# A change to a kernel

A Trainium2 kernel in Tile for eight cores. Each change is traced through the code before it is run; then its result is given, and at the end why.

## The inputs

From the reference program:

~~~python
kernel_name = 'mk_prb_d1_jaxref_r4_6976b7'
~~~

The reference program's inputs, by name, type and shape, before any split over the cores:

~~~text
L0_attn_x: bfloat16 [4, 2048, 256]
L0_attn_Wq: bfloat16 [256, 1024]
L0_attn_Wk: bfloat16 [256, 1024]
L0_attn_Wv: bfloat16 [256, 512]
L0_attn_conv_q: bfloat16 [1024, 4]
L0_attn_conv_k: bfloat16 [1024, 4]
L0_attn_conv_v: bfloat16 [512, 4]
L0_attn_Wb: bfloat16 [256, 8]
L0_attn_Wa: bfloat16 [256, 8]
L0_attn_A_log: bfloat16 [8]
L0_attn_dt_bias: bfloat16 [8]
L0_attn_Wg: bfloat16 [256, 512]
L0_attn_norm_w: bfloat16 [64]
L0_attn_Wo: bfloat16 [512, 256]
L0_ffn_Wg: bfloat16 [256, 8]
L0_ffn_W1: bfloat16 [8, 256, 512]
L0_ffn_b1: bfloat16 [8, 512]
L0_ffn_W2: bfloat16 [8, 512, 256]
L0_ffn_b2: bfloat16 [8, 256]
~~~

## The kernel

This version passes the check below.

~~~python
import concourse.bass as bass
import concourse.tile as tile
from concourse import mybir
from concourse.kernels.custom_comms.mesh import tile_mesh_allgather_device
F32 = mybir.dt.float32
BF16 = mybir.dt.bfloat16
F16 = mybir.dt.float16
I32 = mybir.dt.int32
AF = mybir.ActivationFunctionType
OP = mybir.AluOpType
AX = mybir.AxisListType
P = 128
NT = 16
NG = 4
H = 4
DV = 64
E = 4
NE = 8
OWN = 8
NS = 23
LEVELS = (2, 4, 8, 16, 32, 64)
def input_shard_spec():
    b = ("core_a", "core_b")
    return {
        "L0_attn_x": (b, None, None),
        "L0_attn_Wq": (None, "hbm"),
        "L0_attn_Wk": (None, "hbm"),
        "L0_attn_Wv": (None, "hbm"),
        "L0_attn_conv_q": ("hbm", None),
        "L0_attn_conv_k": ("hbm", None),
        "L0_attn_conv_v": ("hbm", None),
        "L0_attn_Wb": (None, "hbm"),
        "L0_attn_Wa": (None, "hbm"),
        "L0_attn_A_log": ("hbm",),
        "L0_attn_dt_bias": ("hbm",),
        "L0_attn_Wg": (None, "hbm"),
        "L0_attn_Wo": ("hbm", None),
    }
def bc(ap, axis, n):
    a = ap.unsqueeze(axis)
    shape = list(a.shape)
    shape[axis] = n
    return a.to_broadcast(shape)
def kernel(tc, ins, outs):
    nc = tc.nc
    ins = {k: v[tuple(slice(None) for _ in v.shape)] for k, v in ins.items()}
    out = outs[0]
    V, S, G, PE = nc.vector, nc.scalar, nc.gpsimd, nc.tensor
    x_d = ins["L0_attn_x"]
    pid = V.partition_id()
    own0 = V.snap((pid % 2) * OWN)
    half0 = V.snap(pid % 2)
    from contextlib import ExitStack
    with ExitStack() as st:
        cst = st.enter_context(tc.sbuf_pool(name="cst", bufs=1))
        wk = st.enter_context(tc.sbuf_pool(name="wk", bufs=2))
        ps = st.enter_context(tc.psum_pool(name="ps", bufs=1))
        late = st.enter_context(tc.sbuf_pool(name="late", bufs=1))
        wsrc_cm = tc.sbuf_pool(name="wsrc", bufs=1)
        wsrc = wsrc_cm.__enter__()
        setup_cm = tc.sbuf_pool(name="setup", bufs=1)
        su = setup_cm.__enter__()
        def psum(tag, shape, dt=F32, bufs=2):
            return ps.tile(shape, dt, name=tag, tag=tag, bufs=bufs)
        x2 = cst.tile([P, 2, NT, 256], BF16, name="x2", tag="x2")
        x_sb, xn_all = x2[:, 0], x2[:, 1]
        xr = x_d[0].rearrange("(n p) d -> p n d", p=P)
        for g in range(NG):
            (nc.sync if g % 2 == 0 else nc.scalar).dma_start(
                out=x_sb[:, 4 * g:4 * g + 4, :], in_=xr[:, 4 * g:4 * g + 4, :])
        wsm = cst.tile([P, 2, 16], BF16, name="wsm")
        for i, (nm, c0, c1) in enumerate((("L0_ffn_Wg", 0, 8), ("L0_attn_Wb", 8, 12), ("L0_attn_Wa", 12, 16))):
            nc.sync.dma_start(out=wsm[:, :, c0:c1], in_=ins[nm].rearrange("(k p) c -> p k c", p=P))
        alog = cst.tile([P, H], BF16, name="alog")
        nc.sync.dma_start(out=alog[:], in_=ins["L0_attn_A_log"].partition_broadcast(P))
        dtb = cst.tile([P, H], BF16, name="dtb")
        nc.sync.dma_start(out=dtb[:], in_=ins["L0_attn_dt_bias"].partition_broadcast(P))
        cw = cst.tile([P, 2, H, 4], BF16, name="cw")
        wkq = cst.tile([P, 2, 2, 512], BF16, name="wkq")
        for w, nm in enumerate("kq"):
            nc.scalar.dma_start(out=cw[:, w], in_=ins["L0_attn_conv_" + nm].rearrange("(h p) j -> p h j", p=P))
            nc.scalar.dma_start(out=wkq[:, w], in_=ins["L0_attn_W" + nm].rearrange("(k p) c -> p k c", p=P))
        wrawv = wsrc.tile([P, 2, 256], BF16, name="wrawv")
        cwbv = wsrc.tile([P, 256, 4], BF16, name="cwbv")
        nc.scalar.dma_start(out=wrawv[:], in_=ins["L0_attn_Wv"].rearrange("(k p) c -> p k c", p=P))
        nc.scalar.dma_start(out=cwbv[:], in_=ins["L0_attn_conv_v"].partition_broadcast(P))
        b1 = cst.tile([P, 512], BF16, name="b1")
        V.memset(b1[:], 0.0)
        nc.sync.dma_start(out=b1[0:NE, :], in_=ins["L0_ffn_b1"])
        dram = st.enter_context(tc.tile_pool(name="dram", bufs=1, space=bass.MemoryType.DRAM))
        xn_d = dram.tile([OWN * P, 256], BF16, name="xn_d")
        y_d = dram.tile([NS * P, 256], BF16, name="y_d")
        wg = cst.tile([P, 2, 256], BF16, name="wg")
        nc.sync.dma_start(out=wg[:], in_=ins["L0_attn_Wg"].rearrange("(k p) c -> p k c", p=P))
        wo_raw = su.tile([P, 2, 256], BF16, name="wo_raw")
        nc.sync.dma_start(out=wo_raw[:], in_=ins["L0_attn_Wo"].rearrange("(k p) c -> p k c", p=P))
        nw = cst.tile([P, 1], BF16, name="nw")
        for r in range(2):
            nc.sync.dma_start(out=nw[64 * r:64 * r + 64, :], in_=ins["L0_attn_norm_w"].unsqueeze(1))
        b2 = cst.tile([P, 256], BF16, name="b2")
        V.memset(b2[:], 0.0)
        nc.sync.dma_start(out=b2[0:NE, :], in_=ins["L0_ffn_b2"])
        i32f = cst.tile([P, P], F32, name="i32f")
        G.memset(i32f[:], 0.0)
        G.affine_select(out=i32f[:], in_=i32f[:], compare_op=OP.not_equal, fill=1.0, base=0,
                        pattern=[[-1, P]], channel_multiplier=1)
        ib = cst.tile([P, P], BF16, name="ib")
        G.tensor_copy(ib[:], i32f[:])
        ih = cst.tile([P, P], F16, name="ih")
        G.tensor_copy(ih[:], i32f[:])
        u128 = cst.tile([P, P], F32, name="u128")
        G.memset(u128[:], 1.0)
        G.affine_select(out=u128[:], in_=u128[:], compare_op=OP.is_ge, fill=0.0, base=0,
                        pattern=[[1, P]], channel_multiplier=-1)
        ones32 = cst.tile([P, P], F32, name="ones32")
        G.memset(ones32[:], 1.0)
        onesb = cst.tile([P, P], BF16, name="onesb")
        G.memset(onesb[:], 1.0)
        rev8 = cst.tile([P, 8], F32, name="rev8")
        for e in range(8):
            G.memset(rev8[:, e:e + 1], 8.0 - e)
        negm = cst.tile([P, P], BF16, name="negm")
        G.memset(negm[:], 0.0)
        G.affine_select(out=negm[:], in_=negm[:], compare_op=OP.is_ge, fill=-1e30, base=0,
                        pattern=[[1, P]], channel_multiplier=-1)
        us = cst.tile([P, P], BF16, name="us")
        G.memset(us[:], 1.0)
        G.affine_select(out=us[:], in_=us[:], compare_op=OP.is_ge, fill=0.0, base=-1,
                        pattern=[[1, P]], channel_multiplier=-1)
        iok = cst.tile([P, NS], F32, name="iok")
        G.iota(iok[:], pattern=[[1, NS]], base=0, channel_multiplier=0, allow_small_or_imprecise_dtypes=True)
        ior = cst.tile([P, P], F32, name="ior")
        G.iota(ior[:], pattern=[[1, P]], base=0, channel_multiplier=0, allow_small_or_imprecise_dtypes=True)
        iot = cst.tile([P, OWN], F32, name="iot")
        G.iota(iot[:], pattern=[[P, OWN]], base=0, channel_multiplier=1, allow_small_or_imprecise_dtypes=True)
        iop = cst.tile([P, 1], F32, name="iop")
        G.iota(iop[:], pattern=[[0, 1]], base=0, channel_multiplier=1, allow_small_or_imprecise_dtypes=True)
        alt = cst.tile([P, 3], F32, name="alt")
        G.memset(alt[:], 1.0)
        G.memset(alt[:, 1:2], 0.0)
        sel = cst.tile([96, 32], BF16, name="sel")
        G.tensor_tensor(sel[:], ib[0:96, 0:32], ib[0:96, 32:64], OP.add)
        G.tensor_tensor(sel[:], sel[:], ib[0:96, 64:96], OP.add)
        dg = cst.tile([P, 2, H, 4, P], BF16, name="dg")
        for w in range(2):
            G.tensor_tensor(dg[:, w].rearrange("p h j c -> p (h j) c"), bc(ib[:], 1, 16),
                            bc(cw[:, w].rearrange("p h j -> p (h j)"), 2, P), OP.mult)
        wfv = cst.tile([P, 2, 4, 256], BF16, name="wfv")
        for k in range(2):
            for j in range(4):
                G.tensor_tensor(wfv[:, k, j, :], wrawv[:, k, :], cwbv[:, :, j], OP.mult)
        def rsqrt(pool, xin, shape, tagp, iters=3):
            it = pool.tile(shape, I32, name=tagp + "i", tag=tagp + "i")
            y = pool.tile(shape, F32, name=tagp + "y", tag=tagp + "y")
            t = pool.tile(shape, F32, name=tagp + "t", tag=tagp + "t")
            V.tensor_scalar(it[:], xin.bitcast(I32), 1, None, OP.logical_shift_right)
            V.tensor_scalar(y[:].bitcast(I32), it[:], -1.0, float(0x5F3759DF), OP.mult, OP.add)
            for _ in range(iters):
                V.tensor_tensor(t[:], y[:], y[:], OP.mult)
                V.scalar_tensor_tensor(t[:], xin, -0.5, t[:], OP.mult, OP.mult)
                V.scalar_tensor_tensor(y[:], t[:], 1.5, y[:], OP.add, OP.mult)
            return y
        mv = cst.tile([P, NT, 2], F32, name="mv")
        xnT = cst.tile([P, 2, 3 + NT * P], BF16, name="xnT")
        G.memset(xnT[:, :, 0:3], 0.0)
        sm_ps = psum("pA", [P, NT, 16])
        for t in range(NT):
            bs = wk.tile([P, 6], F32, name="bs", bufs=4)
            V.bn_stats(bs[:], x_sb[:, t, :])
            V.bn_aggr(mv[:, t, :], bs[:])
        ve = su.tile([P, NT], F32, name="ve")
        V.tensor_scalar(ve[:], mv[:, :, 1], 1e-5, None, OP.add)
        rstd = rsqrt(cst, ve[:], [P, NT], "ln")
        nmr = su.tile([P, NT], F32, name="nmr")
        V.scalar_tensor_tensor(nmr[:], mv[:, :, 0], -1.0, rstd[:], OP.mult, OP.mult)
        for g in range(NG):
            xT = su.tile([P, 2, 512], BF16, name="xT", bufs=3)
            for k in range(2):
                pt = psum("pB", [P, 512], BF16)
                for i in range(4):
                    t = 4 * g + i
                    PE.transpose(pt[:, i * P:(i + 1) * P], x_sb[:, t, k * P:(k + 1) * P], ib[:])
                S.activation(xT[:, k, :], pt[:], AF.Copy)
            for i in range(4):
                t = 4 * g + i
                for k in range(2):
                    PE.matmul(sm_ps[:, t, :], xT[:, k, i * P:(i + 1) * P], wsm[:, k, :], start=(k == 0), stop=(k == 1))
        cs_ps = psum("pB", [P, 16])
        for k in range(2):
            PE.matmul(cs_ps[:], onesb[:], wsm[:, k, :], start=(k == 0), stop=(k == 1))
        csum = cst.tile([P, 16], F32, name="csum")
        V.tensor_copy(csum[:], cs_ps[:])
        z = cst.tile([P, NT, 16], F32, name="z")
        tmp = su.tile([P, NT, 16], F32, name="ztmp")
        V.tensor_tensor(tmp[:], bc(mv[:, :, 0], 2, 16), bc(csum[:], 1, NT), OP.mult)
        V.tensor_tensor(z[:], sm_ps[:], tmp[:], OP.subtract)
        V.tensor_tensor(z[:], z[:], bc(rstd[:], 2, 16), OP.mult)
        for g in range(NG):
            xns = []
            for i in range(4):
                t = 4 * g + i
                xn = xn_all[:, t, :]
                if i % 2 == 0:
                    V.tensor_scalar(xn, x_sb[:, t, :], mv[:, t, 0:1], rstd[:, t:t + 1], OP.subtract, OP.mult)
                else:
                    S.activation(xn, x_sb[:, t, :], AF.Identity, bias=nmr[:, t:t + 1], scale=rstd[:, t:t + 1])
                xns.append(xn)
            for k in range(2):
                pt = psum("pC", [P, 512], BF16, bufs=3)
                for i in range(4):
                    PE.transpose(pt[:, i * P:(i + 1) * P], xn_all[:, 4 * g + i, k * P:(k + 1) * P], ib[:])
                dst = xnT[:, k, 3 + g * 512:3 + (g + 1) * 512]
                if k == 0:
                    V.tensor_copy(dst, pt[:])
                else:
                    S.activation(dst, pt[:], AF.Copy)
        xo = late.tile([P, OWN, 256], BF16, name="xo", tag="kq", bufs=3)
        V.tensor_copy(xo[:], xn_all[:, bass.ds(own0, OWN), :])
        nc.sync.dma_start(out=xn_d[:].rearrange("(n p) d -> p n d", p=P), in_=xo[:])
        gate_acts = []
        def sm(name, shape=None, pool=None):
            return (pool or su).tile(shape or [P, NT, H], F32, name=name)
        ab = sm("ab")
        V.scalar_tensor_tensor(ab[:], z[:, :, 8:12], -1.0, z[:, :, 8:12], OP.mult, OP.min)
        eb = sm("eb")
        S.activation(eb[:], ab[:], AF.Exp)
        nb = sm("nb")
        V.scalar_tensor_tensor(nb[:], z[:, :, 8:12], 0.0, eb[:], OP.is_ge, OP.max)
        V.tensor_scalar(eb[:], eb[:], 1.0, None, OP.add)
        V.reciprocal(eb[:], eb[:])
        beta = cst.tile([P, NT, H], F32, name="beta")
        V.tensor_tensor(beta[:], nb[:], eb[:], OP.mult)
        u = sm("u")
        V.tensor_tensor(u[:], z[:, :, 12:16], bc(dtb[:], 1, NT), OP.add)
        au = sm("au")
        V.scalar_tensor_tensor(au[:], u[:], -1.0, u[:], OP.mult, OP.min)
        yy = sm("yy")
        S.activation(yy[:], au[:], AF.Exp)
        ea = sm("ea", [P, H])
        S.activation(ea[:], alog[:], AF.Exp)
        ww = sm("ww")
        V.tensor_scalar(ww[:], yy[:], 1.0, None, OP.add)
        ln = sm("ln")
        gate_acts.append(S.activation(ln[:], ww[:], AF.Ln))
        wm = sm("wm")
        V.tensor_scalar(wm[:], ww[:], -1.0, None, OP.add)
        isz = sm("isz")
        V.tensor_scalar(isz[:], wm[:], 0.0, None, OP.is_equal)
        V.tensor_tensor(wm[:], wm[:], isz[:], OP.add)
        V.tensor_tensor(ln[:], ln[:], isz[:], OP.add)
        V.reciprocal(wm[:], wm[:])
        V.tensor_tensor(ln[:], ln[:], wm[:], OP.mult)
        V.tensor_tensor(ln[:], ln[:], yy[:], OP.mult)
        V.scalar_tensor_tensor(ln[:], u[:], 0.0, ln[:], OP.max, OP.add)
        gg = cst.tile([P, NT, H], F32, name="gg")
        V.scalar_tensor_tensor(gg[:], ln[:], -1.0, bc(ea[:], 1, NT), OP.mult, OP.mult)
        ggf = gg[:].rearrange("p n h -> p (n h)")
        gc_ps = psum("pB", [P, 64])
        PE.matmul(gc_ps[:], u128[:], ggf, start=True, stop=True)
        gcum = cst.tile([P, 64], F32, name="gcum")
        V.tensor_copy(gcum[:], gc_ps[:])
        ngc = cst.tile([P, 64], F32, name="ngc")
        V.tensor_scalar(ngc[:], gcum[:], -1.0, None, OP.mult)
        l = su.tile([P, OWN, NE], F32, name="l")
        V.tensor_copy(l[:], z[:, bass.ds(own0, OWN), 0:NE])
        def first_onehot(lv, tagp):
            m = sm(tagp + "m", [P, OWN])
            V.tensor_reduce(m[:], lv, AX.X, OP.max)
            eq = sm(tagp + "eq", [P, OWN, NE])
            V.tensor_tensor(eq[:], lv, bc(m[:], 2, NE), OP.is_equal)
            V.tensor_tensor(eq[:], eq[:], bc(rev8[:], 1, OWN), OP.mult)
            mx = sm(tagp + "mx", [P, OWN])
            V.tensor_reduce(mx[:], eq[:], AX.X, OP.max)
            V.tensor_tensor(eq[:], eq[:], bc(mx[:], 2, NE), OP.is_equal)
            return m, eq
        ma, oh1 = first_onehot(l[:], "r1")
        l2 = sm("l2", [P, OWN, NE])
        V.scalar_tensor_tensor(l2[:], oh1[:], -1e30, l[:], OP.mult, OP.add)
        mb, oh2 = first_onehot(l2[:], "r2")
        apad = su.tile([P, 2 * OWN, NE], BF16, name="apad")
        G.memset(apad[:, 0:OWN, :], 0.0)
        V.tensor_tensor(apad[:, OWN:, :], oh1[:], oh2[:], OP.add)
        rk_ps = psum("pB", [P, OWN, NE])
        PE.matmul(rk_ps[:], us[:], apad[:, OWN:, :], start=True, stop=False)
        for sh in range(1, OWN):
            PE.matmul(rk_ps[:], onesb[:], apad[:, OWN - sh:2 * OWN - sh, :], start=False, stop=(sh == OWN - 1))
        ct_ps = psum("pB", [P, NE])
        for n in range(OWN):
            PE.matmul(ct_ps[:], onesb[:], apad[:, OWN + n, :], start=(n == 0), stop=(n == OWN - 1))
        cti = su.tile([P, NE], I32, name="cti")
        V.tensor_scalar(cti[:], ct_ps[:], 127.0, None, OP.add)
        V.tensor_scalar(cti[:], cti[:], 7, None, OP.logical_shift_right)
        pre = [su.tile([P, 2 * NE], F32, name="pre%d" % i) for i in range(4)]
        for t in pre:
            G.memset(t[:, 0:NE], 0.0)
        V.tensor_copy(pre[0][:, NE:], cti[:])
        for i, sh in enumerate((1, 2, 4)):
            V.tensor_tensor(pre[i + 1][:, NE:], pre[i][:, NE:], pre[i][:, NE - sh:2 * NE - sh], OP.add)
        ends_ = pre[3][:, NE:]
        base = pre[3][:, NE - 1:2 * NE - 1]
        slot = sm("slot", [P, OWN, NE])
        V.scalar_tensor_tensor(slot[:], bc(base, 1, OWN), float(P), rk_ps[:], OP.mult, OP.add)
        idx = []
        slf = su.tile([P, 2, OWN], F32, name="slf")
        for i, oh in enumerate((oh1, oh2)):
            V.tensor_tensor(oh[:], oh[:], slot[:], OP.mult)
            V.tensor_reduce(slf[:, i, :], oh[:], AX.X, OP.add)
        sli = cst.tile([P, 2, OWN], mybir.dt.uint32, name="sli")
        V.tensor_copy(sli[:], slf[:])
        row = su.tile([P, 2 * OWN], mybir.dt.uint32, name="row")
        til = su.tile([P, 2 * OWN], mybir.dt.uint32, name="til")
        slv = sli[:].rearrange("p i n -> p (i n)")
        V.tensor_scalar(row[:], slv, P - 1, None, OP.bitwise_and)
        V.tensor_scalar(til[:], slv, 7, None, OP.logical_shift_right)
        rowf = su.tile([P, 2 * OWN], F32, name="rowf")
        V.tensor_copy(rowf[:], row[:])
        tilf = su.tile([P, 2, OWN], F32, name="tilf")
        V.tensor_copy(tilf[:].rearrange("p i n -> p (i n)"), til[:])
        ohp = su.tile([P, 2 * OWN, P], F16, name="ohp")
        V.tensor_tensor(ohp[:], bc(rowf[:], 2, P), bc(ior[:], 1, 2 * OWN), OP.is_equal)
        ohk = su.tile([P, 2, OWN, NS], F16, name="ohk")
        for i in range(2):
            V.tensor_tensor(ohk[:, i], bc(tilf[:, i], 2, NS), bc(iok[:], 1, OWN), OP.is_equal)
            V.tensor_tensor(ohk[:, i], ohk[:, i], bc(iot[:], 2, NS), OP.mult)
        tk_ps = psum("pB", [P, NS])
        for x in range(2 * OWN):
            PE.matmul(tk_ps[:], ohp[:, x, :], ohk[:, x // OWN, x % OWN, :], start=(x == 0), stop=(x == 2 * OWN - 1))
        tok = cst.tile([P, NS], mybir.dt.uint32, name="tok")
        V.tensor_copy(tok[:], tk_ps[:])
        cmp_ = su.tile([P, NS, NE], F32, name="cmp_")
        V.tensor_tensor(cmp_[:], bc(ends_, 1, NS), bc(iok[:], 2, NE), OP.is_le)
        eidf = su.tile([P, NS], F32, name="eidf")
        V.tensor_reduce(eidf[:], cmp_[:], AX.X, OP.add)
        V.tensor_scalar(eidf[:], eidf[:], float(NE - 1), None, OP.min)
        eid = cst.tile([1, NS], I32, name="eid")
        V.tensor_copy(eid[:], eidf[0:1, :])
        eoh = cst.tile([P, NS], BF16, name="eoh")
        V.tensor_scalar(eoh[:], eidf[:], iop[:], None, OP.is_equal)
        own = cst.tile([P, 2], F32, name="own")
        V.tensor_copy(own[:], alt[:, bass.ds(half0, 2)])
        F = cst.tile([P, OWN, 256], BF16, name="F")
        V.tensor_copy(F[:], x_sb[:, bass.ds(own0, OWN), :])
        lm = cst.tile([P, len(LEVELS), 64], F32, name="lm")
        G.memset(lm[:], -1.0)
        for li, s in enumerate(LEVELS):
            v = lm[:, li, :].rearrange("p (m c) -> p m c", c=s)
            G.affine_select(out=v, in_=v, compare_op=OP.is_ge, fill=0.0, base=0,
                            pattern=[[-2 * s, 64 // s], [0, s]], channel_multiplier=1)
            G.affine_select(out=v, in_=v, compare_op=OP.is_ge, fill=0.0, base=s - 1,
                            pattern=[[2 * s, 64 // s], [0, s]], channel_multiplier=-1)
            G.affine_select(out=v, in_=v, compare_op=OP.not_equal, fill=1.0, base=-s,
                            pattern=[[-2 * s, 64 // s], [-1, s]], channel_multiplier=1)
        m1f = su.tile([P, 64, 2], F32, name="m1f")
        G.memset(m1f[:], 0.0)
        G.affine_select(out=m1f[:, :, 0:1], in_=m1f[:, :, 0:1], compare_op=OP.not_equal, fill=-1.0, base=-1,
                        pattern=[[-2, 64], [0, 1]], channel_multiplier=1)
        G.affine_select(out=m1f[:], in_=m1f[:], compare_op=OP.not_equal, fill=1.0, base=0,
                        pattern=[[-2, 64], [-1, 2]], channel_multiplier=1)
        m1 = cst.tile([P, P], F16, name="m1")
        G.tensor_copy(m1[:], m1f[:].rearrange("p a b -> p (a b)"))
        wo = cst.tile([P, 2, 256], BF16, name="wo")
        nwf = cst.tile([P, 1], F32, name="nwf")
        V.tensor_copy(nwf[:], nw[:])
        V.tensor_scalar(wo[:], wo_raw[:], nwf[:], None, OP.mult)
        NP = NT // 2
        d_phase = [True]
        pairs = {}
        S0 = wk.tile([P, H, DV], F32, name="Sd")
        G.memset(S0[:], 0.0)
        Sb0 = wk.tile([P, H, DV], BF16, name="Sb")
        G.memset(Sb0[:], 0.0)
        state = {"Sd": S0, "Sb": Sb0}
        silu_after = list(gate_acts)
        silus = []
        def silu(out_, in_):
            with ExitStack() as es:
                for a in silu_after:
                    es.enter_context(tc.issue_after(a.ins))
                silus.append(S.activation(out_, in_, AF.Silu))
        def proj_steps(p):
            d = pairs.setdefault(p, {})
            t0 = p * 256
            steps = []
            def alloc():
                d["kq"] = late.tile([P, H, 2, 256], BF16, name="kq", tag="kq", bufs=3)
                d["vg"] = late.tile([P, 2, 2, 256], BF16, name="vg", bufs=5)
                d["sq"] = late.tile([P, H, 2, 256], BF16, name="sq", bufs=1)
            def qk(h):
                def f():
                    if h == 0:
                        alloc()
                        pT = d["pT"] = late.tile([P, H, 2, 259], BF16, name="pT", bufs=2)
                        if p == 0:
                            G.memset(pT[:, :, :, 0:3], 0.0)
                        else:
                            G.tensor_copy(pT[:, :, :, 0:3], pairs[p - 1]["pT"][:, :, :, 256:259])
                    pT = d["pT"]
                    pp = psum("pA", [P, 2, 256])
                    for w in range(2):
                        for k in range(2):
                            PE.matmul(pp[:, w, :], wkq[:, w, k, h * P:(h + 1) * P],
                                      xnT[:, k, t0 + 3:t0 + 259], start=(k == 0), stop=(k == 1))
                    S.activation(pT[:, h, :, 3:259], pp[:], AF.Copy)
                return f
            def cv_(h):
                def f():
                    pT = d["pT"]
                    cp = psum("pA", [P, 2, 256])
                    for w in range(2):
                        for j in range(4):
                            PE.matmul(cp[:, w, :], dg[:, w, h, j, :], pT[:, h, w, j:j + 256],
                                      start=(j == 0), stop=(j == 3))
                    silu(d["kq"][:, h], cp[:])
                    if h % 2 == 0:
                        V.tensor_tensor(d["sq"][:, h], d["kq"][:, h], d["kq"][:, h], OP.mult)
                    else:
                        S.activation(d["sq"][:, h], d["kq"][:, h], AF.Square)
                return f
            def vgs(i):
                def f():
                    a0 = t0 + i * P
                    pp = psum("pA", [P, 2, 256])
                    n = 0
                    for k in range(2):
                        for j in range(4):
                            PE.matmul(pp[:, 0, :], xnT[:, k, a0 + j:a0 + j + P], wfv[:, k, j, :],
                                      start=(n == 0), stop=(n == 7))
                            n += 1
                    for k in range(2):
                        PE.matmul(pp[:, 1, :], xnT[:, k, a0 + 3:a0 + 3 + P], wg[:, k, :], start=(k == 0), stop=(k == 1))
                    silu(d["vg"][:, i], pp[:])
                return f
            def norms():
                sl = slice(2 * p, 2 * p + 2)
                ss_ps = psum("pB", [P, 2, H, 2])
                for h in range(H):
                    for i in range(2):
                        for w in range(2):
                            PE.matmul(ss_ps[:, i, h, w:w + 1], d["sq"][:, h, w, i * P:(i + 1) * P], onesb[:, 0:1],
                                      start=True, stop=True)
                ss = wk.tile([P, 2, H, 2], F32, name="ss")
                V.tensor_scalar(ss[:], ss_ps[:], 1e-6, None, OP.add)
                rn = rsqrt(wk, ss[:], [P, 2, H, 2], "rn", 2)
                rk = rn[:, :, :, 0]
                d["rkc"] = wk.tile([P, 2, H], F32, name="rkc", bufs=3)
                V.tensor_copy(d["rkc"][:], rk)
                d["bk"] = wk.tile([P, 2, H], F32, name="bk", bufs=3)
                V.tensor_tensor(d["bk"][:], rk, beta[:, sl, :], OP.mult)
                d["nbe"] = wk.tile([P, 2, H], F32, name="nbe", bufs=4)
                V.scalar_tensor_tensor(d["nbe"][:], d["bk"][:], -1.0, eG[:, sl, :], OP.mult, OP.mult)
                d["rkd"] = wk.tile([P, 2, H], F32, name="rkd", bufs=4)
                V.tensor_tensor(d["rkd"][:], rk, eD[:, sl, :], OP.mult)
                d["sq_"] = wk.tile([P, 2, H], F32, name="sq_", bufs=6)
                V.tensor_scalar(d["sq_"][:], rn[:, :, :, 1], float(128 ** -0.5), None, OP.mult)
                d["sqq"] = wk.tile([P, 2, H], F32, name="sqq", bufs=6)
                V.scalar_tensor_tensor(d["sqq"][:], d["sq_"][:], 1.0 / 64, d["sq_"][:], OP.mult, OP.mult)
                d["cv"] = late.tile([P, 2, H, DV], BF16, name="cv", bufs=3)
                V.tensor_tensor(d["cv"][:], d["vg"][:, :, 0, :].rearrange("p n (h d) -> p n h d", h=H),
                                bc(beta[:, sl, :], 3, DV), OP.mult)
            steps += [qk(0), qk(1), cv_(0), cv_(1), qk(2), qk(3), cv_(2), cv_(3), vgs(0), vgs(1)]
            steps.append(norms)
            return steps
        def gram_steps(p):
            d = pairs[p]
            def start():
                kp = psum("pB", [P, 2, H, P], BF16)
                for i in range(2):
                    for h in range(H):
                        PE.transpose(kp[:, i, h, :], d["kq"][:, h, 0, i * P:(i + 1) * P], ib[:])
                d["kt"] = late.tile([P, 2, H, P], BF16, name="kt", bufs=3)
                S.activation(d["kt"][:], kp[:], AF.Copy)
                d["mp"] = late.tile([P, 2, H, 2, P], F16, name="mp", tag="mp", bufs=3)
                d["M"] = late.tile([P, 2, H, P], F16, name="M", bufs=2)
                d["T"] = late.tile([P, 2, H, P], F16, name="T", bufs=2)
                d["Vt"] = late.tile([P, 2, H, P], F16, name="Vt", bufs=3)
            def gram(i, hh):
                def f():
                    cs = slice(i * P, (i + 1) * P)
                    gp = psum("pC", [P, 2, 2, P], bufs=3)
                    for h2 in range(2):
                        h = 2 * hh + h2
                        PE.matmul(gp[:, h2], d["kq"][:, h, 0, cs], d["kq"][:, h, :, cs], start=True, stop=True)
                    for h2 in range(2):
                        h = 2 * hh + h2
                        V.scalar_tensor_tensor(d["mp"][:, i, h], gp[:, h2], d["rkc"][:, i, h:h + 1],
                                               bc(D[:, 2 * p + i, h, :], 1, 2), OP.mult, OP.mult)
                return f
            def nstep(i):
                def f():
                    ap_ = psum("pC", [P, H, P], bufs=3)
                    for h in range(H):
                        PE.matmul(ap_[:, h, :], d["mp"][:, i, h, 0, :], ih[:], start=True, stop=True)
                    M, T = d["M"], d["T"]
                    V.tensor_tensor(M[:, i], ap_[:], bc(d["bk"][:, i, :], 2, P), OP.mult)
                    G.affine_select(out=M[:, i], in_=M[:, i], compare_op=OP.not_equal, fill=1.0, base=0,
                                    pattern=[[0, H], [-1, P]], channel_multiplier=1)
                    V.tensor_tensor(T[:, i], M[:, i], bc(m1[:], 1, H), OP.mult)
                return f
            def vstep(i):
                def f():
                    vp = psum("pC", [P, H, P], bufs=3)
                    for h in range(H):
                        PE.matmul(vp[:, h, :], d["T"][:, i, h, :], ih[:], start=True, stop=True)
                    S.activation(d["Vt"][:, i], vp[:], AF.Copy)
                return f
            return [start] + [gram(i, hh) for i in range(2) for hh in range(2)] + \
                [nstep(0), nstep(1), vstep(0), vstep(1)]
        def inv_steps(p, i0=0, ni=2):
            d = pairs[p]
            steps = []
            def lv(ap, s):
                return ap.rearrange("p (m r c) -> p m r c", r=2, c=s)
            nx = ni * H
            c = {}
            def ystep(li, s):
                def f():
                    yp = psum("pC", [P, nx, 64], bufs=3)
                    for x in range(nx):
                        i, h = i0 + x // H, x % H
                        PE.matmul(yp[:, x, :].rearrange("p (m c) -> p m c", c=s), d["M"][:, i, h, :],
                                  lv(d["Vt"][:, i, h, :], s)[:, :, 1, :], start=True, stop=True)
                    c["Y"] = wk.tile([P, nx, 64], F16, name="Y%d" % ni)
                    V.tensor_tensor(c["Y"][:], yp[:], bc(lm[:, li, :], 1, nx), OP.mult)
                return f
            def wstep(li, s):
                def f():
                    wp = psum("pC", [P, nx, 64], bufs=3)
                    for x in range(nx):
                        i, h = i0 + x // H, x % H
                        PE.matmul(wp[:, x, :], d["T"][:, i, h, :], c["Y"][:, x, :], start=True, stop=True)
                    odd = d["Vt"][:, i0:i0 + ni].rearrange("p i h (m r c) -> p (i h m) r c", r=2, c=s)[:, :, 1, :]
                    S.activation(odd, wp[:].rearrange("p x (m c) -> p (x m) c", c=s), AF.Copy)
                return f
            def tstep(li, s):
                def f():
                    tp = psum("pC", [P, nx, 64], bufs=3)
                    for x in range(nx):
                        i, h = i0 + x // H, x % H
                        PE.matmul(tp[:, x, :].rearrange("p (m c) -> p m c", c=s), d["Vt"][:, i, h, :],
                                  lv(ih[:], s)[:, :, 0, :], start=True, stop=True)
                    ev = d["T"][:, i0:i0 + ni].rearrange("p i h (m r c) -> p (i h m) r c", r=2, c=s)[:, :, 0, :]
                    tv = tp[:].rearrange("p x (m c) -> p (x m) c", c=s)
                    S.activation(ev, tv, AF.Copy)
                return f
            for li, s in enumerate(LEVELS):
                steps.append(ystep(li, s))
                steps.append(wstep(li, s))
                if s < 64:
                    steps.append(tstep(li, s))
            return steps
        def chain_steps(p):
            d = pairs[p]
            steps = []
            def one(i):
                n = 2 * p + i
                cs = slice(i * P, (i + 1) * P)
                c = {}
                def s1():
                    if i == 0:
                        d["o4"] = late2.tile([P, 2, H, DV], F32, name="o4", bufs=4)
                    kqp = psum("pD", [P, 2, H, DV], bufs=1)
                    for w in range(2):
                        for h in range(H):
                            PE.matmul(kqp[:, w, h, :], d["kq"][:, h, w, cs], state["Sb"][:, h, :], start=True, stop=True)
                    rt = wk.tile([P, H, DV], F32, name="rt", bufs=1)
                    V.tensor_tensor(rt[:], kqp[:, 0], bc(d["nbe"][:, i, :], 2, DV), OP.mult)
                    c["R"] = wk.tile([P, H, DV], BF16, name="R")
                    V.tensor_tensor(c["R"][:], rt[:], d["cv"][:, i], OP.add)
                    c["oq"] = wk.tile([P, H, DV], F32, name="oq", bufs=1)
                    V.tensor_tensor(c["oq"][:], kqp[:, 1], bc(eG[:, n, :], 2, DV), OP.mult)
                def s2():
                    up = psum("pD", [P, H, DV], bufs=1)
                    for h in range(H):
                        PE.matmul(up[:, h, :], d["Vt"][:, i, h, :], c["R"][:, h, :], start=True, stop=True)
                    if n < NT - 1:
                        c["U2"] = wk.tile([P, H, DV], BF16, name="U2")
                        V.tensor_tensor(c["U2"][:], up[:], bc(d["rkd"][:, i, :], 2, DV), OP.mult)
                    c["U"] = wk.tile([P, H, DV], BF16, name="U")
                    S.activation(c["U"][:], up[:], AF.Copy)
                def s3():
                    so = psum("pD", [P, 2, H, DV], bufs=1)
                    if n < NT - 1:
                        for h in range(H):
                            PE.matmul(so[:, 0, h, :], d["kt"][:, i, h, :], c["U2"][:, h, :], start=True, stop=True)
                        Sb = wk.tile([P, H, DV], BF16, name="Sb")
                        V.tensor_tensor(Sb[:], so[:, 0], state["Sd"][:], OP.add)
                        if n < NT - 2:
                            S32 = wk.tile([P, H, DV], F32, name="S32")
                            V.tensor_tensor(S32[:], so[:, 0], state["Sd"][:], OP.add)
                            Sd = wk.tile([P, H, DV], F32, name="Sd")
                            G.tensor_tensor(Sd[:], S32[:], bc(dec[:, n + 1, :], 2, DV), OP.mult)
                            state["Sd"] = Sd
                        state["Sb"] = Sb
                    for h in range(H):
                        PE.matmul(so[:, 1, h, :], d["mp"][:, i, h, 1, :], c["U"][:, h, :], start=True, stop=True)
                    V.tensor_tensor(d["o4"][:, i], c["oq"][:], so[:, 1], OP.add)
                return [s1, s2, s3]
            return [one(0), one(1)]
        def out_steps(p, i0=0, ni=2):
            d = pairs[p]
            c = {}
            last = ni == 1
            def o1():
                o4 = d["o4"][:, i0:i0 + ni].rearrange("p n h d -> p (n h) d")
                eng = V if last else G
                o2 = late2.tile([P, ni * H, DV], F32, name="o2")
                eng.tensor_tensor(o2[:], o4, o4, OP.mult)
                gt = late2.tile([P, ni * H, DV], F32, name="gt", bufs=1)
                G.tensor_tensor(gt[:].rearrange("p (n h) d -> p n (h d)", n=ni),
                                d["o4"][:, i0:i0 + ni].rearrange("p n h d -> p n (h d)"), d["vg"][:, i0:i0 + ni, 1, :], OP.mult)
                os_ = wk.tile([P, ni * H], F32, name="os_")
                V.tensor_reduce(os_[:], o2[:], AX.X, OP.add)
                sqf = d["sq_"][:, i0:i0 + ni].rearrange("p n h -> p (n h)")
                va = wk.tile([P, ni * H], F32, name="va")
                V.tensor_tensor(va[:], d["sqq"][:, i0:i0 + ni].rearrange("p n h -> p (n h)"), os_[:], OP.mult)
                V.tensor_scalar(va[:], va[:], 1e-5, None, OP.add)
                yv = rsqrt(wk, va[:], [P, ni * H], "on", 2)
                fv = wk.tile([P, ni * H], F32, name="fv")
                V.tensor_tensor(fv[:], yv[:], sqf, OP.mult)
                c["og"] = late2.tile([P, ni, 256], BF16, name="og", bufs=2)
                V.tensor_tensor(c["og"][:].rearrange("p n (h d) -> p (n h) d", h=H), gt[:], bc(fv[:], 2, DV), OP.mult)
            def o2_():
                pt = psum("pB", [P, ni, 2, P], BF16)
                for i in range(ni):
                    for k in range(2):
                        PE.transpose(pt[:, i, k, :], c["og"][:, i, k * P:(k + 1) * P], ib[:])
                ot = late2.tile([P, ni, 2, P], BF16, name="ot", bufs=2)
                S.activation(ot[:], pt[:], AF.Copy)
                if i0 == 0:
                    d["part"] = late2.tile([P, 2, 256], BF16, name="part", bufs=2)
                part = d["part"]
                pp = psum("pB", [P, ni, 256])
                for i in range(ni):
                    n = 2 * p + i0 + i
                    for k in range(2):
                        PE.matmul(pp[:, i, :], ot[:, i, k, :], wo[:, k, :], start=(k == 0), stop=(k == 1))
                o = (2 * p + i0) % OWN
                V.scalar_tensor_tensor(part[:, i0:i0 + ni, :], F[:, o:o + ni, :], own[:, p // 4:p // 4 + 1], pp[:],
                                       OP.mult, OP.add)
            def exch():
                if last:
                    every = late.tile([P, 8, 256], BF16, name="everyl", tag="mp", bufs=3)
                else:
                    every = late2.tile([P, 8, 512], BF16, name="every")
                tile_mesh_allgather_device(tc, every[:], d["part"][:, i0:i0 + ni].rearrange("p n d -> p (n d)"),
                                           "R p f -> S p R f", replica_groups=[list(range(8))])
                n0 = 2 * p + i0
                for b in range(4):
                    res = late2.tile([P, ni, 256], BF16, name="res", bufs=3)
                    eng = V if p >= NP - 2 else G
                    eng.tensor_tensor(res[:].rearrange("p n d -> p (n d)"), every[:, 2 * b, :], every[:, 2 * b + 1, :], OP.add)
                    q = nc.scalar if last and b >= 2 else nc.sync
                    q.dma_start(out=out[b].rearrange("(n p) d -> p n d", p=P)[:, n0:n0 + ni, :], in_=res[:])
            return [o1, o2_, exch]
        def ffn_steps():
            steps = []
            xgs = {}
            ys = {}
            def load(q):
                def f():
                    nk = min(4, NS - 4 * q)
                    xg = late.tile([P, 4, 256], BF16, name="xg", bufs=2)
                    for i in range(nk):
                        G.indirect_dma_start(xg[:, i, :], None, xn_d[:],
                                             bass.IndirectOffsetOnAxis(ap=tok[:, 4 * q + i:4 * q + i + 1], axis=0))
                    pt = psum("pB", [P, 4, 2, P], BF16)
                    for i in range(nk):
                        for k in range(2):
                            PE.transpose(pt[:, i, k, :], xg[:, i, k * P:(k + 1) * P], ib[:])
                    xgs[q] = late.tile([P, 4, 2, P], BF16, name="xgT", bufs=2)
                    if d_phase[0]:
                        V.tensor_copy(xgs[q][:, 0:nk], pt[:, 0:nk])
                    else:
                        S.activation(xgs[q][:, 0:nk], pt[:, 0:nk], AF.Copy)
                return f
            def tile_(k):
                def f():
                    xt = xgs[k // 4][:, k % 4]
                    e = nc.sync.value_load(eid[0:1, k:k + 1], min_val=0, max_val=NE - 1)
                    w1 = late.tile([P, 2, 512], BF16, name="w1", bufs=4)
                    nc.sync.dma_start(out=w1[:], in_=ins["L0_ffn_W1"][bass.ds(e, 1)].rearrange("e (k p) c -> p (e k) c", p=P))
                    w2 = late.tile([P, 4, 256], BF16, name="w2", bufs=4)
                    nc.sync.dma_start(out=w2[:], in_=ins["L0_ffn_W2"][bass.ds(e, 1)].rearrange("e (k p) c -> p (e k) c", p=P))
                    oh = eoh[:, k:k + 1].to_broadcast([P, P])
                    hp = psum("pA", [P, 4, P])
                    for m in range(4):
                        for kc in range(2):
                            PE.matmul(hp[:, m, :], w1[:, kc, m * P:(m + 1) * P], xt[:, kc, :],
                                      start=(kc == 0), stop=False)
                        PE.matmul(hp[:, m, :], b1[:, m * P:(m + 1) * P], oh, start=False, stop=True)
                    hT = late.tile([P, 4, P], BF16, name="hT", bufs=3)
                    if d_phase[0]:
                        V.tensor_scalar(hT[:], hp[:], 0.0, None, OP.max)
                    else:
                        S.activation(hT[:], hp[:], AF.Relu)
                    if k % 2 == 0:
                        ys[k // 2] = (psum("pB", [P, 2, 256]), late.tile([P, 2, 256], BF16, name="ysb", bufs=2))
                    yp, ysb = ys[k // 2]
                    for m in range(4):
                        PE.matmul(yp[:, k % 2, :], hT[:, m, :], w2[:, m, :], start=(m == 0), stop=False)
                    PE.matmul(yp[:, k % 2, :], oh, b2[:], start=False, stop=True)
                    if k % 2 == 1 or k == NS - 1:
                        n_ = k % 2 + 1
                        if d_phase[0]:
                            V.tensor_copy(ysb[:, 0:n_], yp[:, 0:n_])
                        else:
                            S.activation(ysb[:, 0:n_], yp[:, 0:n_], AF.Copy)
                        r0 = (k - k % 2) * P
                        nc.sync.dma_start(out=y_d[r0:r0 + n_ * P, :].rearrange("(k p) d -> p k d", p=P), in_=ysb[:, 0:n_])
                return f
            def comb(n):
                def f():
                    acc = late.tile([P, 256], F32, name="acc", bufs=1)
                    for i, w in enumerate((sc1, sc2)):
                        src, dst = (F[:, n, :], acc[:]) if i == 0 else (acc[:], F[:, n, :])
                        yg = late.tile([P, 256], BF16, name="yg", bufs=4)
                        G.indirect_dma_start(yg[:], None, y_d[:], bass.IndirectOffsetOnAxis(ap=sli[:, i, n:n + 1], axis=0))
                        V.scalar_tensor_tensor(dst, yg[:], w[:, n:n + 1], src, OP.mult, OP.add)
                return f
            for k in range(NS):
                if k % 4 == 0:
                    steps.append(load(k // 4))
                steps.append(tile_(k))
            return steps, [comb(n) for n in range(OWN)]
        URG = 300
        def merge(*lists, urgent=0):
            pos = []
            for li, l in enumerate(lists):
                for i, f in enumerate(l):
                    pos.append(((i + 0.5) / len(l), li, i, f))
            for _, li, _, f in sorted(pos, key=lambda v: v[:3]):
                if li < urgent:
                    with tc.high_priority(offset=URG):
                        f()
                else:
                    f()
        p0 = proj_steps(0)
        merge(p0[:-1])
        with ExitStack() as es:
            for a in silus:
                es.enter_context(tc.issue_after(a.ins))
            gt_ps = psum("pB", [P, 64])
            PE.matmul(gt_ps[:], ones32[:], ggf, start=True, stop=True)
            eG = cst.tile([P, NT, H], F32, name="eG")
            S.activation(eG[:].rearrange("p n h -> p (n h)"), gcum[:], AF.Exp)
            dec = cst.tile([P, NT, H], F32, name="dec")
            S.activation(dec[:].rearrange("p n h -> p (n h)"), gt_ps[:], AF.Exp)
            ed_t = sm("ed_t", [P, 64])
            V.tensor_tensor(ed_t[:], gt_ps[:], gcum[:], OP.subtract)
            V.tensor_scalar(ed_t[:], ed_t[:], 0.0, None, OP.min)
            eD = cst.tile([P, NT, H], F32, name="eD")
            S.activation(eD[:].rearrange("p n h -> p (n h)"), ed_t[:], AF.Exp)
            dl = sm("dl", [P, OWN])
            V.tensor_tensor(dl[:], mb[:], ma[:], OP.subtract)
            e2 = sm("e2", [P, OWN])
            S.activation(e2[:], dl[:], AF.Exp)
            s1 = sm("s1", [P, OWN])
            V.tensor_scalar(s1[:], e2[:], 1.0, None, OP.add)
            sc1 = cst.tile([P, OWN], F32, name="sc1")
            V.reciprocal(sc1[:], s1[:])
            sc2 = cst.tile([P, OWN], F32, name="sc2")
            V.tensor_tensor(sc2[:], e2[:], sc1[:], OP.mult)
        p0[-1]()
        D = cst.tile([P, NT, H, P], F16, name="D", tag="x2")
        d_acts = []
        parts_ = []
        def d_half(half):
            g3 = su.tile([P, 3, 32], F32, name="g3", bufs=2)
            V.tensor_copy(g3[:], bc(ggf[:, 32 * half:32 * half + 32], 1, 3))
            gt_ = psum("pD", [96, P], bufs=1)
            PE.matmul(gt_[:], g3[:].rearrange("p r c -> p (r c)"), u128[:], start=True, stop=True)
            parts = su.tile([96, P], BF16, name="parts", bufs=2)
            rem = su.tile([96, P], F32, name="rem", bufs=2)
            V.tensor_copy(parts[:], gt_[:])
            V.tensor_tensor(rem[:], gt_[:], parts[:], OP.subtract)
            for q in (32, 64):
                V.tensor_copy(parts[q:q + 32, :], rem[q:q + 32, :])
            V.tensor_tensor(rem[64:96, :], rem[64:96, :], parts[64:96, :], OP.subtract)
            V.tensor_copy(parts[64:96, :], rem[64:96, :])
            parts_.append(parts)
        def d_step(n):
            def f():
                dp = psum("pC", [P, H, P], bufs=3) if n < 4 else psum("pD", [P, H, P], bufs=1) if n % 2 else psum("pB", [P, H, P])
                for h in range(H):
                    c = 4 * (n % 8) + h
                    PE.matmul(dp[:, h, :], sel[:, c:c + 1].to_broadcast([96, P]), parts_[n // 8][:], start=True, stop=False)
                    PE.matmul(dp[:, h, :], ib[:], negm[:], start=False, stop=True)
                for h in range(H):
                    with ExitStack() as es:
                        for a in silus[:6]:
                            es.enter_context(tc.issue_after(a.ins))
                        d_acts.append(S.activation(D[:, n, h, :], dp[:, h, :], AF.Exp,
                                                   bias=ngc[:, 4 * n + h:4 * n + h + 1]))
            return f
        d_half(0)
        d_half(1)
        merge([d_step(n) for n in range(4)])
        ffn, combs = ffn_steps()
        merge([d_step(n) for n in range(4, NT)], gram_steps(0), ffn[:6], urgent=1)
        silu_after[:] = d_acts
        setup_cm.__exit__(None, None, None)
        wsrc_cm.__exit__(None, None, None)
        late2 = st.enter_context(tc.sbuf_pool(name="late2", bufs=1))
        d_phase[0] = False
        share = [ffn[6:15], ffn[15:22], ffn[22:], combs]
        outs_after = {3: (0, 1), 4: (2, 3), 5: (4,), 6: (5,)}
        for s in range(NP - 1):
            f = share[s] if s < len(share) else []
            urgent = [inv_steps(s)]
            if s >= 1:
                c0, c1 = chain_steps(s - 1)
                urgent.append(c0 + c1)
            merge(*urgent, proj_steps(s + 1) + gram_steps(s + 1), f, urgent=len(urgent))
            for p in outs_after.get(s, ()):
                merge(out_steps(p))
        p = NP - 1
        c0, c1 = chain_steps(p - 1)
        merge(inv_steps(p, 0, 1), inv_steps(p, 1, 1), c0 + c1, urgent=3)
        c0, c1 = chain_steps(p)
        merge(c0, urgent=1)
        merge(c1, out_steps(p - 1), urgent=1)
        merge(out_steps(p, 0, 1))
        merge(out_steps(p, 1, 1))
~~~

## The check

Each version is built for the chip and then run in the instruction-level simulator with its race detector on. The run must end, and the outputs must be finite and agree with the reference within bounds. A version can fail by a data race, a semaphore race, a deadlock, NaN or inf, wrong values, a read of memory that it has not written, or a refusal by the build. The simulator fills memory that was never written with NaN and refuses most reads of bytes that still belong to an earlier tile. Tile gives a tile its slot at its first write; tiles of one tag take their slots in the order in which the code first writes them, while other ready work may be reordered; a deadlock over slots is found when the kernel is built.

## Change 1, to the kernel above

~~~diff
--- before.py
+++ after.py
@@ -519,7 +519,7 @@
                         i, h = i0 + x // H, x % H
                         PE.matmul(yp[:, x, :].rearrange("p (m c) -> p m c", c=s), d["M"][:, i, h, :],
                                   lv(d["Vt"][:, i, h, :], s)[:, :, 1, :], start=True, stop=True)
-                    c["Y"] = wk.tile([P, nx, 64], F16, name="Y%d" % ni)
+                    c["Y"] = wk.tile([P, nx, 64], F16, name="Y%d" % ni, tag="Y2" if ni == 2 else "Y1%d" % (2 * (p % 2) + i0), bufs=ni)
                     V.tensor_tensor(c["Y"][:], yp[:], bc(lm[:, li, :], 1, nx), OP.mult)
                 return f
             def wstep(li, s):
@@ -803,19 +803,23 @@
         late2 = st.enter_context(tc.sbuf_pool(name="late2", bufs=1))
         d_phase[0] = False
         share = [ffn[6:15], ffn[15:22], ffn[22:], combs]
-        outs_after = {3: (0, 1), 4: (2, 3), 5: (4,), 6: (5,)}
-        for s in range(NP - 1):
+        outs_after = {3: (0, 1), 4: (2, 3), 5: (4,)}
+        for s in range(NP - 2):
             f = share[s] if s < len(share) else []
             urgent = [inv_steps(s)]
             if s >= 1:
                 c0, c1 = chain_steps(s - 1)
                 urgent.append(c0 + c1)
-            merge(*urgent, proj_steps(s + 1) + gram_steps(s + 1), f, urgent=len(urgent))
+            more = proj_steps(s + 2) if s == NP - 3 else []
+            merge(*urgent, proj_steps(s + 1) + gram_steps(s + 1) + more, f, urgent=len(urgent))
             for p in outs_after.get(s, ()):
                 merge(out_steps(p))
         p = NP - 1
+        c0, c1 = chain_steps(p - 2)
+        pairwise = [f for two in zip(inv_steps(p, 0, 1), inv_steps(p, 1, 1)) for f in two]
+        merge(inv_steps(p - 1, 0, 1), inv_steps(p - 1, 1, 1), c0 + c1, gram_steps(p) + pairwise, urgent=4)
         c0, c1 = chain_steps(p - 1)
-        merge(inv_steps(p, 0, 1), inv_steps(p, 1, 1), c0 + c1, urgent=3)
+        merge(c0 + c1, out_steps(p - 2), urgent=1)
         c0, c1 = chain_steps(p)
         merge(c0, urgent=1)
         merge(c1, out_steps(p - 1), urgent=1)
~~~

### Trace

1. The diff, hunk by hunk.
   - `ystep`: `c["Y"]` gets an explicit tag: `"Y2"` with bufs 2, or `"Y1%d" % (2 * (p % 2) + i0)` with bufs 1. The pool is still `wk`, the tile [P, nx, 64] F16.
   - Main loop: `range(NP - 2)`, so s = 0..5. `outs_after` loses entry 6. At s = 5, `more = proj_steps(7)` joins the non-urgent list. Tags touched include `kq`, `vg`, `sq`, `pT`, `rkc`, `bk`, `nbe`, `rkd`, `sq_`, `sqq`, `cv`, PSUM `pA`/`pB`.
   - Tail: a new merge of `inv_steps(6,0,1)`, `inv_steps(6,1,1)`, chain(5), and `gram_steps(7) + pairwise`, all urgent. Tags include `M`, `T`, `Vt`, `kt`, `mp`, `Y1x`, PSUM `pB`/`pC`/`pD`.
   - Tail: chain(6) is merged with `out_steps(5)`. The later lines stay.

2. Is all work still issued once and in order? Projections: 0 before the loop, s+1 for s = 0..5 gives 1..6, and 7 comes from `more`. Grams: 0, then 1..6, then 7 in the tail. Inversions: 0..5 in the loop, 6 and 7 in the tail. Chains: s = 1..5 gives 0..4, then 5, 6, 7. Outs: 0,1 after s=3; 2,3 after s=4; 4 after s=5; then 5, 6, 7. Nothing is dropped or doubled. `state["Sd"]` and `state["Sb"]` are read when each `s1`/`s3` runs, and n rises 0..15 without a gap, so the recurrence is unchanged.

3. Are dictionary keys present when read? `gram_steps(7)` begins with `d = pairs[p]`; `proj_steps(7)` ran `pairs.setdefault(p, {})` at s = 5. `gram_steps(6) + more` at s = 5 evaluates left to right after `proj_steps(6)`. `d["M"]` and `d["Vt"]` in `inv_steps(7,…)` are looked up inside `f`, after `start` ran, because `pairwise` follows gram in one list and `merge` keeps a list's order. `norms` of pair 7, which sets `rkc`, `bk` and `cv`, is the last of the s = 5 list. This closes.

4. Does pair 7's dependence on gram hold per half? `inv_steps` has 5·3 + 2 = 17 steps for each half, so `zip` loses none and `pairwise` has 34. The first `ystep` reads M and Vt after `vstep(1)`, the ninth gram step. Each half keeps its own `c = {}`, and writes only `d["Vt"][:, i0:i0 + ni]` and `d["T"][:, i0:i0 + ni]`.

5. The Y slots. Pair 6 yields tags Y10 and Y11; pair 7 yields Y12 and Y13. One slot each. Trip li=0: `ystep` writes Y and `wstep` reads it. At li=1 the next Y needs the slot, whose last reader is the previous `wstep`, earlier in the same list. The same holds at li=5 (s=64). `p` here is the parameter of `inv_steps`, not the kernel's loop variable, so the tags cannot drift. Suspicion: could Y10 and Y12 collide if parity were equal? 6 % 2 = 0 and 7 % 2 = 1, so no. The `Y2` tag keeps two slots.

6. Prefetching pair 7 while pair 5 is being inverted: does any tag need a slot whose last reader comes later in the code? The s = 5 list has 11 + 9 + 11 = 31 steps; proj(7) starts at index 20, position 20.5/31 = 0.66.
   - `kq`, 3 slots: kq7 takes kq4's. The last read of kq4 is chain(4) i=1 `s1`, step 3 of 6, position 3.5/6 = 0.58. That is earlier, and kq7's first write (`cv_(0)`, index 22) is later still.
   - `cv`, 3 slots: cv7 is made in `norms`, position 0.98; cv4 is last read in the same `s1`.
   - `vg`, 5 slots: vg7 needs vg2, last read by out(2) after s=4.
   - `sq_` and `sqq`, 6 slots: pair 7 needs pair 1, whose out ran after s=3.
   - `nbe` and `rkd`, 4 slots: they need pair 3, whose chain ran at s=4.
   - `rkc` and `bk`, 3 slots: they need pair 4, read by gram(4) at s=3.
   - `pT`, 2 slots: pT7 needs pT5, last read in proj(6)'s `qk(0)`; its left edge comes from `pairs[6]["pT"]`, which is still live.
   - `sq`, 1 slot: sq6 is last read by `norms` of pair 6, index 10; sq7 is written from index 22.
   No wait points forward.

7. The tail merge, same question.
   - `M` and `T`, 2 slots: pair 7 takes pair 5's, last read by inv(5) at s=5. Pairs 6 and 7 then occupy both, exactly enough.
   - `Vt`, `kt`, `mp`, 3 slots: pair 7 takes pair 4's, last read in chain(4) `s2`/`s3` at s=5. Pairs 5, 6, 7 are live, and chain(5) reads pair 5 in this merge with no eighth pair claiming it.
   - `everyl` under tag `mp`: the two tiles take mp5's and mp6's slots, both free after chains 5 and 6.
   - `o4`, 4 slots: o4(5), o4(6), o4(7) take those of pairs 1, 2, 3, whose outs are done.

8. PSUM. The tags give pA 2 + pB 2 + pC 3 + pD 1 = 8 banks, unchanged. Could five streams holding three pC slots lock up? Every step that uses pC allocates one pC tile, fills it and evacuates it within the same function. `ystep` needs the prior `wstep` of that half finished, but that `wstep` claimed its pC tile earlier in code. Tag order follows code order, so the earliest unfinished step can always proceed. The `[P, 4, 64]` F32 tile is 1 KiB, inside one bank. Each matmul there has `start=True, stop=True`, so the bit-clearing of neighbouring columns described in the Trainium skill's PSUM page harms no open accumulation.

9. Space. `wk` grows from 2 × 512 B to 4 × 512 B for the one-half Y, +1024 B per partition. Totals: cst 57952, wk 16192, late 103552, late2 29696 (larger than wsrc plus setup, about 25 KB). The sum is 207392 B. The Trainium skill's SBUF page gives about 208 KiB usable, so about 5400 B remain. Any buffer inside the all-gather helper is not visible, though it exists already.

10. Outputs. out(5) runs beside chain(6), reading `o4`, `vg`, `sq_` of pair 5, complete after the preceding merge. Its o = 10 % 8 = 2 and own column 1 are unchanged. The all-gathers run 4, 5, 6, 7a, 7b on every core alike. `part` and `every` slots turn over in that order; `every` (1 slot) for out(6) waits on out(5)'s four adds, earlier in code.

11. Does raised priority break an order? It only moves ready work, and `silu` carries `issue_after` edges to `d_acts` that lie long before. Data edges still gate gram(7) on norms(7). No new engine or operand form appears: the one-half inversion existed for pair 7, and pair 6 only changes the indices.

12. Weighing: the riskiest access is kq7 overwriting kq4 during s = 5, closed by chain(4)'s second `s1` at 0.58 against 0.66. Next come the fully occupied `M`/`T` pairs, closed by inv(5) ending in the loop. The residue is the 1 KiB growth with about 5400 B left. The forecast is that the version passes.

Verdict before the run: it passes the check (chance of passing: 90 in 100).

### Result

The version passed the check.

## Why change 1 passed

A near version deadlocked:

~~~text
concourse.bass_interp.DeadlockException: Deadlock detected!
Tile Y1_5515 (needed by I-5516, InstTensorTensor from kernel.py::523) is waiting for a slot of tag 'Y1' (without tag= or offset=, a tile's tag is its name) of pool 'wk' (bufs=2); all of that tag's slots are held by Y1_5501, Y1_5508.
If the tiles on a line above must be live at the same time, raise bufs= for their tag or give some of them another tag.
Core 0, ins I-5540, InstMatmult from kernel.py::530 deadlocked waiting for instruction I-5516, InstTensorTensor from kernel.py::523 to complete in instruction I-5540
[cut]
~~~

From that version to this one:

~~~diff
--- before.py
+++ after.py
@@ -520,5 +520,5 @@
                         PE.matmul(yp[:, x, :].rearrange("p (m c) -> p m c", c=s), d["M"][:, i, h, :],
                                   lv(d["Vt"][:, i, h, :], s)[:, :, 1, :], start=True, stop=True)
-                    c["Y"] = wk.tile([P, nx, 64], F16, name="Y%d" % ni)
+                    c["Y"] = wk.tile([P, nx, 64], F16, name="Y%d" % ni, tag="Y2" if ni == 2 else "Y1%d" % (2 * (p % 2) + i0), bufs=ni)
                     V.tensor_tensor(c["Y"][:], yp[:], bc(lm[:, li, :], 1, nx), OP.mult)
                 return f
~~~

The easiest place to break was the one-half Y tile. The tail runs four one-half inversions together: pair 6's two lists and pair 7's two, zipped in `pairwise`. `merge` sorts by `(i + 0.5) / len(l)`. The second `ystep` of both pair 6 halves stands at 3.5/17 = 0.206, pair 7's first two at 9.5/43 = 0.221 and 10.5/43 = 0.244, and pair 6's matching `wstep`s only at 4.5/17 = 0.265. Four Y writes thus come before the first read that frees one.

With `name="Y%d" % ni` alone, all four share tag `Y1`, bufs=2. The message shows that tag short of slots: Y1_5515 waits while Y1_5501 and Y1_5508 hold both slots. I-5540 is a `wstep` matmul waiting for I-5516. Likely it reads the Y tile that I-5516 must first write; the message names no half, and the cut part leaves the full cycle unshown.

`tag="Y2" if ni == 2 else "Y1%d" % (2 * (p % 2) + i0)` with `bufs=ni` gives tags Y10 to Y13, one slot each. A Y then waits only for its own half's previous `wstep`, earlier in the code. The rule, from the check's text and the message: tiles of one tag take slots in code order, while other ready work may be reordered, so a slot must not depend on a later reader that itself has to wait, directly or through other work, for the write that needs the slot.

On a chip. No chip run of this version is shown, and a pass in the simulator leaves that open.

The trace in hindsight. The forecast was right. Step 5 decided it: four tags, one slot each, last reader earlier in the same list. The recount agrees: 17 steps a half, 34 in `pairwise`, 31 in the s = 5 list, and 57952 + 16192 + 103552 + 29696 = 207392 B, leaving about 5400 B of about 208 KiB. Step 12 ranked kq7 over kq4 as riskiest; the near run puts the danger at Y, and step 5 had not worked out what two shared slots would do. Step 9 left the all-gather helper's buffers unseen; the pass settles that the build finds space. It also settles the doubts on prefetching pair 7 and on `M` and `T` being fully occupied.

To carry over. When a change interleaves more copies of a step that writes a tile in one list entry and reads it in a later one, work out the merged order and count the writes before the first freeing read against the tag's bufs. Separate tags per stream keep each wait behind that stream's own earlier reader.
